# DLRM tower: embedding gather, compressed interaction network layers and top MLP

A Trainium2 kernel in raw Bass, and a series of changes to it. Each change is traced through the code, then its result is given.

The kernel works through eight tiles of 128 samples, the first and (except on SP) the last unrolled and the others in a `Fori` loop that each engine runs for itself. GPSIMD gathers embeddings, and SP stores them transposed in DRAM and reloads them broadcast as `x0_by_f` and `x0_by_g`. The vector engine multiplies the two for layer 1 and makes `products` for layer 2. The tensor engine runs the matmuls, and the scalar and vector engines read PSUM. Later work per tile is cut into numbered steps that share PSUM banks, run one tile behind, and drain through the list `END`; explicit semaphore counts order everything across engines.

## The inputs

The reference program's inputs, by name, type and shape:

~~~text
dense_ctx: float32 [1024, 16]
ids: int32 [1024, 24]
tbl_0: float32 [125000, 16]
tbl_1: float32 [1000, 16]
tbl_2: float32 [1000, 16]
tbl_3: float32 [1000, 16]
tbl_4: float32 [1250, 16]
tbl_5: float32 [12500, 16]
tbl_6: float32 [1250, 16]
tbl_7: float32 [12500, 16]
tbl_8: float32 [125000, 16]
tbl_9: float32 [1250, 16]
tbl_10: float32 [1000, 16]
tbl_11: float32 [12500, 16]
tbl_12: float32 [12500, 16]
tbl_13: float32 [1000, 16]
tbl_14: float32 [12500, 16]
tbl_15: float32 [1250, 16]
tbl_16: float32 [1000, 16]
tbl_17: float32 [1250, 16]
tbl_18: float32 [125000, 16]
tbl_19: float32 [12500, 16]
tbl_20: float32 [125000, 16]
tbl_21: float32 [1250, 16]
tbl_22: float32 [12500, 16]
tbl_23: float32 [1000, 16]
W_top1: float32 [208, 512]
b_top1: float32 [512]
W_top2: float32 [512, 256]
b_top2: float32 [256]
W_top3: float32 [256, 1]
L0_rec_W0: float32 [576, 64]
L0_rec_W1: float32 [1536, 64]
L0_rec_W2: float32 [1536, 64]
~~~

## The kernel

This version passes the check below.

~~~python
from contextlib import ExitStack
import numpy as np
import concourse.bass as bass
from concourse import mybir
F32 = mybir.dt.float32
F32R = mybir.dt.float32r
I32 = mybir.dt.int32
ALU = mybir.AluOpType
ACT = mybir.ActivationFunctionType
P = 128
BATCH, FEATURES, DIM, HIDDEN = 1024, 24, 16, 64
TILES = BATCH // P
CHUNK = 512
PAIR = 2 * CHUNK
COLUMNS = DIM * P
FB, HB = 8, 16
NI, NJ = FEATURES // FB, HIDDEN // HB
RING = 4
GROUP = P // DIM
GROUPS = P // GROUP
BATCHES = 4
PER_BATCH = GROUPS // BATCHES
HALF_F = FEATURES // 2
BLOCK = (HALF_F + 1) * GROUP
TOP1, TOP2 = 512, 256
N_DENSE = 16
M1, M2 = TOP1 // P, TOP2 // P
def dlrm_cin_tower(nc, ids, tables, w0, w0_mirror, w1, w2, top1, top1_bias, top2, top2_bias, top3,
                   dense_t, identity, select_h, same_sample, out):
    with ExitStack() as ctx:
        def sb(name, shape, dtype=F32):
            return ctx.enter_context(nc.sbuf_tensor(name, shape, dtype))
        def ps(name, shape):
            return ctx.enter_context(nc.psum_tensor(name, shape, F32))
        def sem(name):
            return ctx.enter_context(nc.semaphore(name))
        x0_rows = nc.dram_tensor("x0_rows", [TILES, (FEATURES + FB) * DIM, P], F32, kind="Internal").ap()
        x0_groups = nc.dram_tensor("x0_groups", [TILES, P, DIM, FEATURES], F32, kind="Internal").ap()
        x0_f = x0_rows.rearrange("s (f d) b -> s f (d b)", d=DIM)
        ids_all = sb("ids_all", [P, TILES, FEATURES], I32)
        ids_tile = sb("ids_tile", [P, FEATURES], I32)
        embedded = sb("embedded", [P, FEATURES * DIM])
        x0_t = sb("x0_t", [P, NI, P])
        x0_by_f = sb("x0_by_f", [P, 2, NI, PAIR])
        x0_by_g = sb("x0_by_g", [P, 2, NI, PAIR])
        x1_split = sb("x1_split", [P, 2, PAIR], F32R)
        products = sb("products", [P, RING, NI, PAIR])
        embedded_df = sb("embedded_df", [P, DIM, FEATURES])
        x2 = sb("x2", [HIDDEN, P, DIM])
        grouped_x2 = sb("grouped_x2", [P, GROUPS, HIDDEN])
        grouped_x0 = sb("grouped_x0", [P, GROUPS, FEATURES])
        block_x0 = sb("block_x0", [P, GROUPS, 1 + FEATURES, GROUP])
        inter = sb("inter", [P, HALF_F, P])
        z23 = sb("z23", [P, BATCH])
        z1_a = sb("z1_a", [P, CHUNK])
        z1 = sb("z1", [P, BATCH])
        z1_dense = sb("z1_dense", [HIDDEN + N_DENSE, BATCH])
        z1_upper = sb("z1_upper", [HIDDEN, P])
        z3_upper = sb("z3_upper", [HIDDEN, P])
        w0_sb = sb("w0_sb", [P, NI, HIDDEN])
        w1_sb = sb("w1_sb", [P, NJ, NI, HIDDEN])
        w2_sb = sb("w2_sb", [P, HALF_F, HIDDEN])
        top1_z1_dense = sb("top1_z1_dense", [HIDDEN + N_DENSE, TOP1])
        top1_z23 = sb("top1_z23", [P, TOP1])
        top2_sb = sb("top2_sb", [P, M1, TOP2])
        top3_sb = sb("top3_sb", [P, M2])
        bias1 = sb("bias1", [P, M1])
        bias2 = sb("bias2", [P, M2])
        ident = sb("ident", [P, P])
        select = sb("select", [P, NJ, P], F32R)
        sample_mask = sb("sample_mask", [P, GROUP])
        hidden1 = sb("hidden1", [P, M1, P])
        hidden2 = sb("hidden2", [P, M2, P])
        y_row = sb("y_row", [1, BATCH])
        x1_by_h = ps("x1_by_h", [P, 2, PAIR])
        x1_ps = ps("x1_ps", [P, CHUNK])
        x2_ps = ps("x2_ps", [P, CHUNK])
        group_ps = ps("group_ps", [P, 2, CHUNK])
        select_f32 = hidden1[:]
        w0_mirror_sb = hidden2[:].rearrange("p m b -> p (m b)")[:, 0:NI * HIDDEN].rearrange("p (i o) -> p i o", i=NI)
        ids_loaded = sem("ids_loaded")
        loaded = sem("loaded")
        ids_ready = sem("ids_ready")
        gathered = [sem(f"gathered_{i}") for i in range(NI)]
        x0_transposed = sem("x0_transposed")
        x0_t_copied = sem("x0_t_copied")
        x0_permuted = sem("x0_permuted")
        x0_stored = sem("x0_stored")
        head_loaded = [sem(f"head_loaded_{i}") for i in range(NI)]
        by_f_loaded = [[sem(f"by_f_loaded_{c}_{i}") for i in range(NI)] for c in range(2)]
        by_g_loaded = [sem("by_g_loaded_0"), sem("by_g_loaded_1")]
        x0_grouped = sem("x0_grouped")
        w0_ready = sem("w0_ready")
        select_ready = sem("select_ready")
        squares_made = sem("squares_made")
        x1_made = sem("x1_made")
        x1_high = sem("x1_high")
        x1_low = sem("x1_low")
        x1_spread = sem("x1_spread")
        products_made = sem("products_made")
        products_used = sem("products_used")
        x2_copied = sem("x2_copied")
        block_ready = sem("block_ready")
        z1_step = sem("z1_step")
        step_made = sem("step_made")
        step_copied = sem("step_copied")
        z1_moved, z1_added = sem("z1_moved"), sem("z1_added")
        z3_moved, z3_added = sem("z3_moved"), sem("z3_added")
        stored = sem("stored")
        pe_passed, pool_passed = sem("pe_passed"), sem("pool_passed")
        PLACES = (("T0", "T1"), ("T2", "T3"), ("I0", "I1"), ("I2", "I3"), ("Z",),
                  ("A0", "A1"), ("A2", "A3"), ("B0", "B1"), ("Y",))
        STEPS = tuple(name for place in PLACES for name in place)
        OFFSET = {name: n for n, name in enumerate(STEPS)}
        LAST = TILES - 1
        END = tuple((LAST - 1 if before else LAST, name) for before, names in (
            (True, "A0 A1 A2 A3"), (False, "T0 T1 T2 T3 I0 I1 I2 I3"), (True, "B0"), (False, "Z"),
            (True, "B1"), (False, "A0 A1 A2 A3"), (True, "Y"), (False, "B0 B1 Y")) for name in names.split())
        END_FIRST = len(STEPS) * (LAST - 1) + OFFSET["A0"]
        END_NUMBER = {step: END_FIRST + n for n, step in enumerate(END)}
        STEPS_MADE = END_FIRST + len(END)
        END_BANKS = [group_ps[:, (END_FIRST + n) % 2, :] for n in range(2)] + [
            x1_by_h[:, j, u * CHUNK:(u + 1) * CHUNK] for j in range(2) for u in range(2)]
        def in_end(s, name):
            return isinstance(s, int) and (s, name) in END_NUMBER
        def step_number(s, name):
            return END_NUMBER[s, name] if in_end(s, name) else len(STEPS) * s + OFFSET[name]
        def step_bank(s, name):
            if in_end(s, name):
                return END_BANKS[(END_NUMBER[s, name] - END_FIRST) % len(END_BANKS)]
            return group_ps[:, OFFSET[name] % 2, :]
        def x0_bank(s):
            return group_ps[:, 0, :] if isinstance(s, int) and s == 1 else x1_ps
        LOADED = 16 * 15
        block = ctx.enter_context(nc.Block())
        @block.sync
        def _(sp):
            sp.dma_start(ids_all[:], ids.rearrange("s p f -> p s f")).then_inc(ids_loaded, 16)
            for dst, src in (
                (ident[:], identity), (w0_sb[:], w0), (w0_mirror_sb, w0_mirror),
                (select_f32, select_h), (w1_sb[:], w1), (sample_mask[:], same_sample),
                (w2_sb[:], w2), (top1_z1_dense[0:HIDDEN, :], top1[0:HIDDEN, :]),
                (top1_z23[:], top1[HIDDEN:3 * HIDDEN, :]),
                (top1_z1_dense[HIDDEN:, :], top1[3 * HIDDEN:, :]),
                (top2_sb[:], top2.rearrange("(k p) n -> p k n", p=P)), (top3_sb[:], top3),
                (bias1[:], top1_bias), (bias2[:], top2_bias), (z1_dense[HIDDEN:, :], dense_t),
            ):
                sp.dma_start(dst, src).then_inc(loaded, 16)
            def load_by_f(s, c, i):
                sp.dma_start(x0_by_f[:, c, i, :],
                             x0_f[s, FB * i:FB * i + FB, c * PAIR:(c + 1) * PAIR].unsqueeze(0)
                             .broadcast_to([HB, FB, PAIR])).then_inc(by_f_loaded[c][i], 16)
            def load_by_g(s, c, i):
                sp.dma_start(x0_by_g[:, c, i, :],
                             x0_f[s, FB * i:FB * i + HB, c * PAIR:(c + 1) * PAIR].unsqueeze(1)
                             .broadcast_to([HB, FB, PAIR])).then_inc(by_g_loaded[c], 16)
            def load_head_by_f(i):
                sp.dma_start(x0_by_f[:, 0, i, :],
                             x0_f[0, FB * i:FB * i + FB, 0:PAIR].unsqueeze(0)
                             .broadcast_to([HB, FB, PAIR])).then_inc(head_loaded[i], 16)
            def load_head_by_g(i, half):
                f = FB * ((i + half) % NI)
                sp.dma_start(x0_by_g[half * P // 2:(half + 1) * P // 2, 0, i, :],
                             x0_f[0, f:f + FB, 0:PAIR].unsqueeze(1)
                             .broadcast_to([FB, FB, PAIR])).then_inc(head_loaded[i], 16)
            for i in range(NI):
                sp.wait_ge(x0_t_copied, i + 1)
                sp.dma_start(x0_rows[0, i * P:(i + 1) * P, :], x0_t[:, i, :]).then_inc(x0_stored, 16)
                if i == 0:
                    sp.dma_start(x0_rows[0, FEATURES * DIM:, :], x0_t[:, 0, :]).then_inc(x0_stored, 16)
                sp.wait_ge(x0_stored, 32 + 16 * i)
                load_head_by_g((i - 1) % NI, 1)
                load_head_by_f(i)
                load_head_by_g(i, 0)
            for i in range(NI):
                load_by_f(0, 1, i)
                load_by_g(0, 1, i)
            sp.wait_ge(x0_permuted, 1)
            sp.dma_start(x0_groups[0], embedded_df[:]).then_inc(x0_stored, 16)
            with sp.Fori(1, TILES) as s:
                sp.wait_ge(x0_t_copied, s + NI)
                sp.dma_start(x0_rows[s, 0:FEATURES * DIM, :].rearrange("(i p) b -> p i b", p=P),
                             x0_t[:]).then_inc(x0_stored, 16)
                sp.dma_start(x0_rows[s, FEATURES * DIM:, :], x0_t[:, 0, :]).then_inc(x0_stored, 16)
                sp.wait_ge(x0_permuted, s + 1)
                sp.dma_start(x0_groups[s], embedded_df[:]).then_inc(x0_stored, 16)
                sp.wait_ge(x0_stored, 48 * s + 80)
                for c in range(2):
                    sp.wait_ge(x1_made, 2 * s - 1 + c)
                    for i in range(NI):
                        load_by_g(s, c, i)
                    sp.wait_ge(products_made, 8 * s - 4 + 4 * c)
                    for i in range(NI):
                        load_by_f(s, c, i)
        @block.gpsimd
        def _(pool):
            def copy_ids(s):
                nc.gpsimd.tensor_copy(ids_tile[:], ids_all[:, s, :]).then_inc(ids_ready, 1)
                pool.wait_ge(ids_ready, s + 1)
                pool.sem_inc(pool_passed, 1)
            def gather(features):
                for f in features:
                    nc.gpsimd.indirect_dma_start(
                        out=embedded[:, f * DIM:(f + 1) * DIM], out_offset=None, in_=tables[f],
                        in_offset=bass.IndirectOffsetOnAxis(ap=ids_tile[:, f:f + 1], axis=0),
                    ).then_inc(gathered[f // FB], 16)
            def sum_d(s, c):
                part = x1_split[:, c, :].bitcast(F32)
                total = z1[:, bass.ts(s, P)]
                pool.wait_ge(x1_high, 4 * s + 2 * c + 2)
                pool.wait_ge(x1_low, 4 * s + 2 * c + 2)
                done = 7 * s + 3 * c
                if not (isinstance(s, int) and s + c == 0):
                    pool.wait_ge(z1_step, done)
                nc.gpsimd.tensor_tensor(z1_a[:], part[:, 0:CHUNK], part[:, CHUNK:PAIR],
                                        ALU.add).then_inc(z1_step, 1)
                pool.wait_ge(z1_step, done + 1)
                nc.gpsimd.tensor_tensor(z1_a[:, 0:2 * P], z1_a[:, 0:2 * P], z1_a[:, 2 * P:4 * P],
                                        ALU.add).then_inc(z1_step, 1)
                pool.wait_ge(z1_step, done + 2)
                if c == 0:
                    nc.gpsimd.tensor_tensor(total, z1_a[:, 0:P], z1_a[:, P:2 * P],
                                            ALU.add).then_inc(z1_step, 1)
                else:
                    nc.gpsimd.tensor_tensor(z1_a[:, 0:P], z1_a[:, 0:P], z1_a[:, P:2 * P],
                                            ALU.add).then_inc(z1_step, 1)
                    pool.wait_ge(z1_step, done + 3)
                    nc.gpsimd.tensor_tensor(total, total, z1_a[:, 0:P], ALU.add).then_inc(z1_step, 1)
            half = FEATURES // 2
            pool.wait_ge(ids_loaded, 16)
            copy_ids(0)
            gather(range(FEATURES))
            pool.wait_ge(x0_transposed, NI)
            pool.wait_ge(x0_permuted, 1)
            copy_ids(1)
            gather(range(FEATURES))
            sum_d(0, 0)
            with pool.Fori(1, TILES - 1) as s:
                pool.wait_ge(x0_transposed, s + NI)
                pool.wait_ge(x0_permuted, s + 1)
                copy_ids(s + 1)
                gather(range(half))
                sum_d(s - 1, 1)
                gather(range(half, FEATURES))
                sum_d(s, 0)
            sum_d(TILES - 2, 1)
            sum_d(TILES - 1, 0)
            sum_d(TILES - 1, 1)
        @block.tensor
        def _(pe):
            def transpose_x0(s):
                for i in range(NI):
                    pe.wait_ge(gathered[i], 16 * FB * s + 16 * FB)
                    mm = nc.tensor.transpose(x0_bank(s)[:, i * P:(i + 1) * P], embedded[:, i * P:(i + 1) * P],
                                             ident[:])
                mm.then_inc(x0_transposed, 1)
            def layer1(s, c):
                for i in range(NI):
                    pe.wait_ge(squares_made, 2 * NI * s + NI * c + i + 1)
                    for u in range(2):
                        mm = nc.tensor.matmul(x1_ps[u * HIDDEN:(u + 1) * HIDDEN, :], w0_sb[:, i, :],
                                              x0_by_g[:, c, i, u * CHUNK:(u + 1) * CHUNK],
                                              start=(i == 0), stop=(i == NI - 1))
                mm.then_inc(x1_made, 1)
            def spread_x1(s, c, j):
                n = 8 * s + 4 * c + j
                if not (isinstance(s, int) and n < 2):
                    pe.wait_ge(products_made, n - 1)
                if j == 0:
                    pe.wait_ge(x1_high, 4 * s + 2 * c + 2)
                    pe.wait_ge(x1_low, 4 * s + 2 * c + 2)
                for u in range(2):
                    cols = slice(u * CHUNK, (u + 1) * CHUNK)
                    mm = nc.tensor.matmul(x1_by_h[:, j % 2, cols], select[:, j, :], x1_split[:, c, cols],
                                          start=True, stop=True)
                mm.then_inc(x1_spread, 1)
            def layer2(s, c, j):
                pe.wait_ge(products_made, 8 * s + 4 * c + j + 1)
                if j == 0 and not (isinstance(s, int) and 2 * s + c == 0):
                    pe.wait_ge(x2_copied, 4 * s + 2 * c)
                for i in range(NI):
                    for u in range(2):
                        mm = nc.tensor.matmul(x2_ps[u * HIDDEN:(u + 1) * HIDDEN, :], w1_sb[:, j, i, :],
                                              products[:, j % RING, i, u * CHUNK:(u + 1) * CHUNK],
                                              start=(j == 0 and i == 0), stop=(j == NJ - 1 and i == NI - 1))
                mm.then_inc(products_used, 1)
            def transpose_groups(bank, s, k):
                if k == 0:
                    pe.wait_ge(x2_copied, 4 * s + 4)
                pe.sem_inc(pe_passed, 1)
                columns = x2[:].rearrange("r (g b) d -> r g (b d)", b=GROUP)
                for n in range(PER_BATCH):
                    mm = nc.tensor.transpose(bank[:, n * HIDDEN:(n + 1) * HIDDEN],
                                             columns[:, k * PER_BATCH + n, :], ident[0:HIDDEN, 0:HIDDEN])
                return mm
            def interact_groups(bank, s, k):
                pe.wait_ge(block_ready, 8 * s + 9)
                for n in range(PER_BATCH):
                    g = k * PER_BATCH + n
                    nc.tensor.matmul(bank[0:HIDDEN, n * BLOCK:(n + 1) * BLOCK],
                                     grouped_x2[:, g, :], block_x0[:, g, 0:1 + HALF_F, :],
                                     start=True, stop=True)
                    mm = nc.tensor.matmul(bank[HIDDEN:P, n * BLOCK + GROUP:(n + 1) * BLOCK],
                                          grouped_x2[:, g, :], block_x0[:, g, 1 + HALF_F:, :],
                                          start=True, stop=True)
                return mm
            def sum_z3(bank):
                for k in range(HALF_F):
                    half = k % 2
                    mm = nc.tensor.matmul(bank[half * HIDDEN:(half + 1) * HIDDEN, 0:P], w2_sb[:, k, :],
                                          inter[:, k, :], start=(k < 2), stop=(k >= HALF_F - 2))
                return mm
            def mlp1(bank, s, m):
                cols, units = bass.ts(s, P), slice(m * P, (m + 1) * P)
                if m == 0:
                    pe.wait_ge(z1_added, s + 1)
                    pe.wait_ge(z3_added, s + 1)
                nc.tensor.matmul(bank[:, 0:P], top1_z1_dense[:, units], z1_dense[:, cols],
                                 start=True, stop=False)
                return nc.tensor.matmul(bank[:, 0:P], top1_z23[:, units], z23[:, cols],
                                        start=False, stop=True)
            def mlp2(bank, m):
                for k in range(M1):
                    mm = nc.tensor.matmul(bank[:, 0:P], top2_sb[:, k, m * P:(m + 1) * P], hidden1[:, k, :],
                                          start=(k == 0), stop=(k == M1 - 1))
                return mm
            def mlp3(bank):
                for k in range(M2):
                    mm = nc.tensor.matmul(bank[0:1, 0:P], top3_sb[:, k:k + 1], hidden2[:, k, :],
                                          start=(k == 0), stop=(k == M2 - 1))
                return mm
            def step(s, name):
                number, bank, m = step_number(s, name), step_bank(s, name), int(name[1:] or 0)
                if in_end(s, name):
                    needed = {"I": f"T{m}", "Z": "I3", "B": "A3", "Y": "B1"}.get(name[0])
                    copied = [step_number(s, needed) + 3] if needed else []
                    if number < END_FIRST + 2:
                        copied.append(number + 1)
                    elif number >= END_FIRST + len(END_BANKS):
                        copied.append(number - len(END_BANKS) + 3)
                    if copied:
                        pe.wait_ge(step_copied, max(copied))
                else:
                    pe.wait_ge(step_copied, number + (2 if name in ("Z", "B0", "Y") else 1))
                if name[0] == "T":
                    mm = transpose_groups(bank, s, m)
                elif name[0] == "I":
                    mm = interact_groups(bank, s, m)
                elif name == "Z":
                    mm = sum_z3(bank)
                elif name[0] == "A":
                    mm = mlp1(bank, s, m)
                elif name[0] == "B":
                    mm = mlp2(bank, m)
                else:
                    mm = mlp3(bank)
                mm.then_inc(step_made, 1)
            def steps(s, place):
                if not (isinstance(s, int) and s == 0):
                    for name in PLACES[place]:
                        step(s - 1, name)
            def tile(s, last=False):
                first = isinstance(s, int) and s == 0
                spread_x1(s, 0, 2)
                if not first and not last:
                    transpose_x0(s + 1)
                if not first:
                    layer2(s - 1, 1, 3)
                if not first and not last:
                    pe.wait_ge(x0_t_copied, s + 1 + NI)
                layer1(s, 1)
                steps(s, 0)
                spread_x1(s, 0, 3)
                if first:
                    transpose_x0(1)
                layer2(s, 0, 0)
                steps(s, 1)
                layer2(s, 0, 1)
                steps(s, 2)
                spread_x1(s, 1, 0)
                spread_x1(s, 1, 1)
                layer2(s, 0, 2)
                steps(s, 3)
                spread_x1(s, 1, 2)
                layer2(s, 0, 3)
                steps(s, 4)
                if first:
                    pe.wait_ge(x0_t_copied, 1 + NI)
                elif not last:
                    layer1(s + 1, 0)
                spread_x1(s, 1, 3)
                layer2(s, 1, 0)
                if first:
                    layer2(0, 1, 1)
                    layer1(1, 0)
                    layer2(0, 1, 2)
                    spread_x1(1, 0, 0)
                    spread_x1(1, 0, 1)
                elif last:
                    for j in range(1, NJ):
                        layer2(s, 1, j)
                else:
                    steps(s, 5)
                    layer2(s, 1, 1)
                    steps(s, 6)
                    spread_x1(s + 1, 0, 0)
                    spread_x1(s + 1, 0, 1)
                    steps(s, 7)
                    layer2(s, 1, 2)
                    steps(s, 8)
            pe.wait_ge(loaded, LOADED)
            for i, bank in enumerate((x1_ps, x2_ps, group_ps[:, 0, :])):
                pe.wait_ge(gathered[i], 16 * FB)
                nc.tensor.transpose(bank[:, 0:P], embedded[:, i * P:(i + 1) * P], ident[:]
                                    ).then_inc(x0_transposed, 1)
            pe.wait_ge(w0_ready, 1)
            pe.wait_ge(x0_t_copied, 1)
            layer1(0, 0)
            pe.wait_ge(select_ready, 1)
            spread_x1(0, 0, 0)
            spread_x1(0, 0, 1)
            tile(0)
            with pe.Fori(1, TILES - 1) as s:
                tile(s)
            tile(TILES - 1, last=True)
            for s, name in END:
                step(s, name)
        @block.vector
        def _(dve):
            def square(s, c):
                head = isinstance(s, int) and s + c == 0
                if not head:
                    dve.wait_ge(by_g_loaded[c], 48 * s + 48 * c)
                for i in range(NI):
                    if head:
                        dve.wait_ge(head_loaded[i], 48)
                    else:
                        dve.wait_ge(by_f_loaded[c][i], 16 * s + 16 * c)
                    nc.vector.tensor_tensor(x0_by_g[:, c, i], x0_by_f[:, c, i], x0_by_g[:, c, i],
                                            ALU.mult).then_inc(squares_made, 1)
            def product(s, c, j):
                n = 8 * s + 4 * c + j
                dve.wait_ge(x1_spread, n + 1)
                if not (isinstance(s, int) and n < RING):
                    dve.wait_ge(products_used, n + 1 - RING)
                spread = x1_by_h[:, j % 2, :].unsqueeze(1).broadcast_to([P, NI, PAIR])
                nc.vector.tensor_tensor(products[:, j % RING], x0_by_f[:, c], spread,
                                        ALU.mult).then_inc(products_made, 1)
            def low_part(s, c):
                for u in range(2):
                    dve.wait_ge(x1_high, 4 * s + 2 * c + 1 + u)
                    here, there = slice(u * HIDDEN, (u + 1) * HIDDEN), slice((1 - u) * HIDDEN, (2 - u) * HIDDEN)
                    cols = slice(u * CHUNK, (u + 1) * CHUNK)
                    nc.vector.tensor_tensor(x1_split[there, c, cols], x1_ps[here, :], x1_split[here, c, cols],
                                            ALU.subtract).then_inc(x1_low, 1)
            def add_z1(s):
                dve.wait_ge(z1_moved, s + 1)
                nc.vector.tensor_tensor(z1_dense[0:HIDDEN, bass.ts(s, P)], z1[0:HIDDEN, bass.ts(s, P)],
                                        z1_upper[:], ALU.add).then_inc(z1_added, 1)
            def add_z3(s):
                dve.wait_ge(z3_moved, s + 1)
                nc.vector.tensor_tensor(z23[HIDDEN:P, bass.ts(s, P)], step_bank(s, "Z")[0:HIDDEN, 0:P],
                                        z3_upper[:], ALU.add).then_inc(z3_added, 1)
            def tile(s, last=False):
                for c in range(2):
                    nxt = (s, 1) if c == 0 else None if last else (s + 1, 0)
                    product(s, c, 0)
                    late = isinstance(s, int) and (s, c) == (0, 1)
                    if nxt and not late:
                        square(*nxt)
                    product(s, c, 1)
                    if c == 1 and not late:
                        add_z1(s - 1)
                        add_z3(s - 1)
                    product(s, c, 2)
                    if late:
                        square(*nxt)
                    elif nxt:
                        low_part(*nxt)
                    product(s, c, 3)
                    if late:
                        low_part(*nxt)
            dve.wait_ge(loaded, LOADED)
            nc.vector.tensor_tensor(w0_sb[HIDDEN:P], w0_sb[HIDDEN:P], w0_mirror_sb[HIDDEN:P],
                                    ALU.add).then_inc(w0_ready, 1)
            nc.vector.tensor_copy(select[:], select_f32).then_inc(select_ready, 1)
            square(0, 0)
            low_part(0, 0)
            tile(0)
            with dve.Fori(1, TILES - 1) as s:
                tile(s)
            tile(TILES - 1, last=True)
            add_z1(TILES - 1)
            add_z3(TILES - 1)
        @block.scalar
        def _(act):
            def copy_x0(s):
                for i in range(NI):
                    act.wait_ge(gathered[i], 16 * FB * s + 16 * FB)
                act.wait_ge(x0_stored, 48 * s + 32)
                nc.scalar.activation(embedded_df[:], embedded[:].rearrange("p (f d) -> p d f", d=DIM),
                                     ACT.Copy).then_inc(x0_permuted, 1)
                act.wait_ge(x0_transposed, s + NI)
                nc.scalar.activation(x0_t[:], x0_bank(s)[:, 0:NI * P].rearrange("p (i b) -> p i b", i=NI),
                                     ACT.Copy).then_inc(x0_t_copied, 1)
            def high_part(s, c):
                act.wait_ge(x1_made, 2 * s + c + 1)
                if not (isinstance(s, int) and s == 0):
                    act.wait_ge(z1_step, 7 * s - 4 + 4 * c)
                    act.wait_ge(x1_spread, 8 * s - 4 + 4 * c)
                for u in range(2):
                    rows, cols = slice(u * HIDDEN, (u + 1) * HIDDEN), slice(u * CHUNK, (u + 1) * CHUNK)
                    nc.scalar.activation(x1_split[rows, c, cols], x1_ps[rows, :],
                                         ACT.Copy).then_inc(x1_high, 1)
            def copy_x2(s, c):
                act.wait_ge(products_used, 8 * s + 4 * c + 4)
                if c == 0 and not (isinstance(s, int) and s == 0):
                    act.wait_ge(step_made, step_number(s - 1, "T3") + 1)
                for u in range(2):
                    d0, dims = 8 * c + 4 * u, CHUNK // P
                    nc.scalar.activation(x2[:, :, d0:d0 + dims].rearrange("r b d -> r d b"),
                                         x2_ps[u * HIDDEN:(u + 1) * HIDDEN, :].rearrange("r (d b) -> r d b", d=dims),
                                         ACT.Copy).then_inc(x2_copied, 1)
            def block_diagonal(s, samples):
                act.wait_ge(x0_grouped, 16 * s + 16)
                for b in samples:
                    nc.scalar.activation(block_x0[:, :, 1:, b], grouped_x0[:], ACT.Copy,
                                         scale=sample_mask[:, b:b + 1]).then_inc(block_ready, 1)
            def load_groups(s, first=False):
                act.wait_ge(x0_stored, 48 * s + 80)
                if not first:
                    act.wait_ge(block_ready, 8 * s + 1)
                act.dma_start(grouped_x0[:], x0_groups[s].rearrange("(g b) d f -> (b d) g f", b=GROUP)
                              ).then_inc(x0_grouped, 16)
            def copy_groups(bank, s, k):
                return nc.scalar.activation(grouped_x2[:, k * PER_BATCH:(k + 1) * PER_BATCH, :],
                                            bank[:, 0:PER_BATCH * HIDDEN].rearrange(
                                                "p (n r) -> p n r", n=PER_BATCH), ACT.Copy)
            def copy_interactions(bank, s, k):
                first = k * PER_BATCH * GROUP
                block = bank[:, 0:PER_BATCH * BLOCK].rearrange("p (n t b) -> p t n b", n=PER_BATCH, b=GROUP)
                nc.scalar.activation(
                    z23[0:HIDDEN, bass.ds(s * P + first, PER_BATCH * GROUP)].rearrange(
                        "p (n b) -> p n b", n=PER_BATCH), block[0:HIDDEN, 0], ACT.Copy)
                return nc.scalar.activation(
                    inter[:, :, first:first + PER_BATCH * GROUP].rearrange("p t (n b) -> p t n b", n=PER_BATCH),
                    block[:, 1:], ACT.Copy)
            def move_z1(s):
                act.wait_ge(z1_step, 7 * s + 7)
                if not (isinstance(s, int) and s == 0):
                    act.wait_ge(z1_added, s)
                nc.scalar.activation(z1_upper[:], z1[HIDDEN:P, bass.ts(s, P)], ACT.Copy).then_inc(z1_moved, 1)
            def move_z3(bank, s):
                if not (isinstance(s, int) and s == 0):
                    act.wait_ge(z3_added, s)
                nc.scalar.activation(z3_upper[:], bank[HIDDEN:P, 0:P], ACT.Copy).then_inc(z3_moved, 1)
                act.wait_ge(z3_moved, s + 1)
                act.sem_inc(step_copied, 1)
            def relu(to, bank, bias, m):
                return nc.scalar.activation(to[:, m, :], bank[:, 0:P], ACT.Relu, bias=bias[:, m:m + 1])
            def copy_step(s, name):
                bank, m = step_bank(s, name), int(name[1:] or 0)
                act.wait_ge(step_made, step_number(s, name) + 1)
                if name[0] == "T":
                    copy_groups(bank, s, m).then_inc(step_copied, 1)
                elif name[0] == "I":
                    copy_interactions(bank, s, m).then_inc(step_copied, 1)
                elif name == "Z":
                    move_z3(bank, s)
                elif name[0] == "A":
                    relu(hidden1, bank, bias1, m).then_inc(step_copied, 1)
                elif name[0] == "B":
                    relu(hidden2, bank, bias2, m).then_inc(step_copied, 1)
                else:
                    nc.scalar.activation(y_row[:, bass.ts(s, P)], bank[0:1, 0:P],
                                         ACT.Copy).then_inc(step_copied, 1)
            def copies(s, place):
                if not (isinstance(s, int) and s == 0):
                    for name in PLACES[place]:
                        copy_step(s - 1, name)
            def tile(s, last=False):
                first = isinstance(s, int) and s == 0
                load_groups(s, first)
                if not first:
                    if not last:
                        copy_x0(s + 1)
                    copy_x2(s - 1, 1)
                high_part(s, 1)
                if first:
                    copy_x0(1)
                copies(s, 0)
                copies(s, 1)
                copies(s, 2)
                copies(s, 3)
                if not first:
                    move_z1(s - 1)
                copy_x2(s, 0)
                copies(s, 4)
                block_diagonal(s, range(GROUP // 2))
                if not last:
                    high_part(s + 1, 0)
                block_diagonal(s, range(GROUP // 2, GROUP))
                if not last:
                    copies(s, 5)
                    copies(s, 6)
                    copies(s, 7)
                    copies(s, 8)
            act.wait_ge(loaded, LOADED)
            act.sem_inc(step_copied, 2)
            nc.scalar.activation(block_x0[:, :, 0, :], sample_mask[:].unsqueeze(1).broadcast_to([P, GROUPS, GROUP]),
                                 ACT.Copy).then_inc(block_ready, 1)
            for i, bank in enumerate((x1_ps, x2_ps, group_ps[:, 0, :])):
                act.wait_ge(x0_transposed, i + 1)
                nc.scalar.activation(x0_t[:, i, :], bank[:, 0:P], ACT.Copy).then_inc(x0_t_copied, 1)
            nc.scalar.activation(embedded_df[:], embedded[:].rearrange("p (f d) -> p d f", d=DIM),
                                 ACT.Copy).then_inc(x0_permuted, 1)
            high_part(0, 0)
            tile(0)
            with act.Fori(1, TILES - 1) as s:
                tile(s)
            tile(TILES - 1, last=True)
            copy_x2(LAST, 1)
            move_z1(LAST)
            for s, name in END:
                copy_step(s, name)
            act.wait_ge(step_copied, STEPS_MADE + 2)
            act.dma_start(out.rearrange("b o -> o b"), y_row[:]).then_inc(stored, 16)
            act.wait_ge(stored, 16)
def constants():
    identity = np.eye(P, dtype=np.float32)
    select_h = np.zeros((2, HIDDEN, NJ, HB, FB), np.float32)
    for j in range(NJ):
        for h in range(HB):
            select_h[:, HB * j + h, j, h, :] = 1.0
    same_sample = np.repeat(np.eye(GROUP, dtype=np.float32), DIM, axis=0)
    return identity, select_h.reshape(P, NJ, P), same_sample
def kernel(**inputs):
    import concourse.bacc as bacc
    from concourse.bass_utils import run_bass_kernel_spmd
    x = {k: np.asarray(v) for k, v in inputs.items()}
    identity, select_h, same_sample = constants()
    w0 = x["L0_rec_W0"].reshape(FEATURES, FEATURES, HIDDEN)
    w0_rows = np.stack([np.roll(w0, -FB * i, axis=1)[FB * i:FB * i + FB, 0:HB] for i in range(NI)])
    w0_back = np.stack([np.roll(w0, -FB * i, axis=0)[0:HB, FB * i:FB * i + FB] for i in range(NI)])
    w0_back[:, 0:FB] = 0.0
    arrays = {
        "ids": x["ids"].reshape(TILES, P, FEATURES),
        "w0": w0_rows.transpose(2, 1, 0, 3).reshape(P, NI, HIDDEN),
        "w0_mirror": w0_back.transpose(1, 2, 0, 3).reshape(P, NI, HIDDEN),
        "w1": x["L0_rec_W1"].reshape(NI, FB, NJ, HB, HIDDEN).transpose(3, 1, 2, 0, 4).reshape(P, NJ, NI, HIDDEN),
        "w2": x["L0_rec_W2"].reshape(2, HALF_F, HIDDEN, HIDDEN).transpose(0, 2, 1, 3).reshape(P, HALF_F, HIDDEN),
        "top1": x["W_top1"], "top1_bias": x["b_top1"].reshape(M1, P).T,
        "top2": x["W_top2"], "top2_bias": x["b_top2"].reshape(M2, P).T,
        "top3": x["W_top3"].reshape(M2, P).T, "dense_t": x["dense_ctx"].T,
        "identity": identity, "select_h": select_h, "same_sample": same_sample,
    }
    names = [f"tbl_{f}" for f in range(FEATURES)]
    arrays.update({n: x[n] for n in names})
    arrays = {f"in_{k}": np.ascontiguousarray(v) for k, v in arrays.items()}
    nc = bacc.Bacc("TRN2", target_bir_lowering=False, num_devices=1)
    aps = {k[3:]: nc.dram_tensor(k, v.shape, mybir.dt.from_np(v.dtype), kind="ExternalInput").ap()
           for k, v in arrays.items()}
    out = nc.dram_tensor("out_y", (BATCH, 1), F32, kind="ExternalOutput").ap()
    dlrm_cin_tower(nc, aps["ids"], [aps[n] for n in names], aps["w0"], aps["w0_mirror"], aps["w1"],
                   aps["w2"], aps["top1"], aps["top1_bias"], aps["top2"], aps["top2_bias"], aps["top3"],
                   aps["dense_t"], aps["identity"], aps["select_h"], aps["same_sample"], out)
    result = run_bass_kernel_spmd(nc, [arrays], core_ids=[0])
    return result.results[0]["out_y"]
~~~

## The check

Each version is built for the chip and then run in the instruction-level simulator with its race detector on. The run must end, and the outputs must be finite and agree with the reference within bounds. A version can fail by a data race (a PSUM bank conflict among them), a semaphore race, a deadlock, NaN or inf, wrong values, a read of memory that it has not written, or a refusal by the build. The simulator fills memory that was never written with NaN and refuses most reads of bytes that still belong to an earlier tile.

## Change 1, to the kernel above

~~~diff
--- before.py
+++ after.py
@@ -87,7 +87,7 @@
         x0_permuted = sem("x0_permuted")
         x0_stored = sem("x0_stored")
         head_loaded = [sem(f"head_loaded_{i}") for i in range(NI)]
-        by_f_loaded = [[sem(f"by_f_loaded_{c}_{i}") for i in range(NI)] for c in range(2)]
+        by_f_loaded = [sem("by_f_loaded_0"), sem("by_f_loaded_1")]
         by_g_loaded = [sem("by_g_loaded_0"), sem("by_g_loaded_1")]
         x0_grouped = sem("x0_grouped")
         w0_ready = sem("w0_ready")
@@ -149,7 +149,7 @@
             def load_by_f(s, c, i):
                 sp.dma_start(x0_by_f[:, c, i, :],
                              x0_f[s, FB * i:FB * i + FB, c * PAIR:(c + 1) * PAIR].unsqueeze(0)
-                             .broadcast_to([HB, FB, PAIR])).then_inc(by_f_loaded[c][i], 16)
+                             .broadcast_to([HB, FB, PAIR])).then_inc(by_f_loaded[c], 16)
             def load_by_g(s, c, i):
                 sp.dma_start(x0_by_g[:, c, i, :],
                              x0_f[s, FB * i:FB * i + HB, c * PAIR:(c + 1) * PAIR].unsqueeze(1)
@@ -255,8 +255,12 @@
                                              ident[:])
                 mm.then_inc(x0_transposed, 1)
             def layer1(s, c):
+                head = isinstance(s, int) and s + c == 0
+                if not head:
+                    pe.wait_ge(squares_made, 2 * s + c + NI)
                 for i in range(NI):
-                    pe.wait_ge(squares_made, 2 * NI * s + NI * c + i + 1)
+                    if head:
+                        pe.wait_ge(squares_made, i + 1)
                     for u in range(2):
                         mm = nc.tensor.matmul(x1_ps[u * HIDDEN:(u + 1) * HIDDEN, :], w0_sb[:, i, :],
                                               x0_by_g[:, c, i, u * CHUNK:(u + 1) * CHUNK],
@@ -428,16 +432,10 @@
         @block.vector
         def _(dve):
             def square(s, c):
-                head = isinstance(s, int) and s + c == 0
-                if not head:
-                    dve.wait_ge(by_g_loaded[c], 48 * s + 48 * c)
-                for i in range(NI):
-                    if head:
-                        dve.wait_ge(head_loaded[i], 48)
-                    else:
-                        dve.wait_ge(by_f_loaded[c][i], 16 * s + 16 * c)
-                    nc.vector.tensor_tensor(x0_by_g[:, c, i], x0_by_f[:, c, i], x0_by_g[:, c, i],
-                                            ALU.mult).then_inc(squares_made, 1)
+                dve.wait_ge(by_f_loaded[c], 48 * s + 48 * c)
+                dve.wait_ge(by_g_loaded[c], 48 * s + 48 * c)
+                nc.vector.tensor_tensor(x0_by_g[:, c], x0_by_f[:, c], x0_by_g[:, c],
+                                        ALU.mult).then_inc(squares_made, 1)
             def product(s, c, j):
                 n = 8 * s + 4 * c + j
                 dve.wait_ge(x1_spread, n + 1)
@@ -484,7 +482,10 @@
             nc.vector.tensor_tensor(w0_sb[HIDDEN:P], w0_sb[HIDDEN:P], w0_mirror_sb[HIDDEN:P],
                                     ALU.add).then_inc(w0_ready, 1)
             nc.vector.tensor_copy(select[:], select_f32).then_inc(select_ready, 1)
-            square(0, 0)
+            for i in range(NI):
+                dve.wait_ge(head_loaded[i], 48)
+                nc.vector.tensor_tensor(x0_by_g[:, 0, i], x0_by_f[:, 0, i], x0_by_g[:, 0, i],
+                                        ALU.mult).then_inc(squares_made, 1)
             low_part(0, 0)
             tile(0)
             with dve.Fori(1, TILES - 1) as s:
~~~

The change gives each column half one `by_f_loaded` semaphore in place of three, squares all `NI` blocks in one vector instruction outside the head, and rewrites the `squares_made` wait in `layer1`. Two things are to be checked: whether `by_f_loaded[c]` at `48 * s + 48 * c` means all three of that half's loads have landed, and whether `2 * s + c + NI` counts exactly through the square `layer1(s, c)` reads.

Half 1 of tile 0 gets three `load_by_f(0, 1, i)`, half 0 of tile 0 gets none because its loads count on `head_loaded`, and every later tile adds three per half at 16 each. Through tile `s` that makes `48 * s + 48 * c`. SP issues a half's next `load_by_f` loads behind `sp.wait_ge(products_made, 8 * s - 4 + 4 * c)`, the count of `product(s - 1, c, 3)`, which stands after `square(s - 1, c)` on the vector queue. The Trainium skill, page "DMA: Bandwidth & Descriptors", warns that a later transfer can fill an earlier one's count. Here the wait asks for everything issued so far, so all three loads have landed.

The head adds 3 to `squares_made`, one per block, matching the `i + 1` waits of `layer1(0, 0)`. Each later `square` adds one, in the order (0, 1), (1, 0), (1, 1), so `square(s, c)` brings the count to `3 + 2 * s + c`. `layer1(0, 1)` waits for 4 and `layer1(1, 0)` for 5. That single instruction writes all of `x0_by_g[:, c]`, so the count covers every block read.

Verdict: it passes the check.

Result: the version passed the check.

## Change 2, to the kernel above

~~~diff
--- before.py
+++ after.py
@@ -114,7 +114,7 @@
         OFFSET = {name: n for n, name in enumerate(STEPS)}
         LAST = TILES - 1
         END = tuple((LAST - 1 if before else LAST, name) for before, names in (
-            (True, "A0 A1 A2 A3"), (False, "T0 T1 T2 T3 I0 I1 I2 I3"), (True, "B0"), (False, "Z"),
+            (True, "A0 A1 A2"), (False, "T0 T1 T2 T3"), (True, "A3"), (False, "I0 I1 I2 I3"), (True, "B0"), (False, "Z"),
             (True, "B1"), (False, "A0 A1 A2 A3"), (True, "Y"), (False, "B0 B1 Y")) for name in names.split())
         END_FIRST = len(STEPS) * (LAST - 1) + OFFSET["A0"]
         END_NUMBER = {step: END_FIRST + n for n, step in enumerate(END)}
@@ -129,6 +129,8 @@
             if in_end(s, name):
                 return END_BANKS[(END_NUMBER[s, name] - END_FIRST) % len(END_BANKS)]
             return group_ps[:, OFFSET[name] % 2, :]
+        def rows_gathered(s, parity):
+            return 8 * FB * (s + 2 - parity)
         def x0_bank(s):
             return group_ps[:, 0, :] if isinstance(s, int) and s == 1 else x1_ps
         LOADED = 16 * 15
~~~

The change moves step `A3` of the last tile but one behind `T0` to `T3` of the last tile in `END`, and adds a helper, `rows_gathered`, that nothing calls. Two things are to be checked: whether every renumbered step finds its `END_BANKS` bank emptied of its earlier contents, and whether `B0` of tile `LAST - 1` still waits until `A3` has been copied into `hidden1`.

`END_FIRST` is 16 * 6 + 9 = 105. `A0` to `A2` of tile `LAST - 1` now hold positions 0 to 2, `T0` to `T3` hold 3 to 6, `A3` holds 7, and the rest keep theirs. PE and ACT both walk `END` in this order. `step_copied` starts at 2 and gains one per copy, so step n is copied at n + 3. From position 6 a step waits for at least `number - len(END_BANKS) + 3`, the copy of its bank's previous holder. Positions 0 and 1 wait for `number + 1`, two steps back in `group_ps`. Positions 2 to 5 take `x1_by_h`, whose last product PE awaited in `layer2(s, 1, 3)`. `Z` stays at 13, and `A0` at 15 waits on `z3_added` before position 19 reuses that bank. Every bank is empty in time.

`B0` of tile `LAST - 1` is number 117. Its `needed` step `A3` is number 112 and gives 115; the bank gives 114, and `max(copied)` takes 115. ACT copies in list order, so 115 includes `A0` to `A3` in `hidden1`. The helper `rows_gathered` is never called.

Verdict: it passes the check.

Result: the version passed the check.

## Change 3, to the kernel above

~~~diff
--- before.py
+++ after.py
@@ -255,8 +255,12 @@
                                              ident[:])
                 mm.then_inc(x0_transposed, 1)
             def layer1(s, c):
+                head = isinstance(s, int) and s + c == 0
+                if not head:
+                    pe.wait_ge(squares_made, 2 * s + c + NI)
                 for i in range(NI):
-                    pe.wait_ge(squares_made, 2 * NI * s + NI * c + i + 1)
+                    if head:
+                        pe.wait_ge(squares_made, i + 1)
                     for u in range(2):
                         mm = nc.tensor.matmul(x1_ps[u * HIDDEN:(u + 1) * HIDDEN, :], w0_sb[:, i, :],
                                               x0_by_g[:, c, i, u * CHUNK:(u + 1) * CHUNK],
~~~

The change makes `layer1` wait once on `squares_made`, for `2 * s + c + NI`, outside the head, and keeps a wait per block for the head; `square` is left as it was. Two things are to be checked: whether that count is reached only after all `NI` blocks of `x0_by_g[:, c]` are squared, and whether the head's `i + 1` waits match the increments of `square(0, 0)`.

`square(s, c)` loops `for i in range(NI)` and puts `.then_inc(squares_made, 1)` on each of three instructions. The vector queue holds `square(0, 0)`, `low_part(0, 0)`, `product(0, 0, 0)`, then `square(0, 1)`. The count is 3 after the head and becomes 4, 5 and 6 as blocks 0, 1 and 2 of `x0_by_g[:, 1]` are written. `layer1(0, 1)` waits for `2 * s + c + NI` = 0 + 1 + 3 = 4 and then issues the matmuls of all three blocks.

Count 4 covers block 0 alone. The wait just before it on the tensor queue, in `spread_x1(0, 0, 2)`, asks `products_made` for 1, which `product(0, 0, 0)` gives ahead of these squares. The matmul with `i` = 1 therefore reads `x0_by_g[:, 1, 1]` while the vector engine may still be writing that block in place, which is a data race.

At the head, `layer1(0, 0)` waits for 1, 2 and 3 and `square(0, 0)` gives exactly those, one per block. That place holds; the first break is in the other half of the same tile.

Verdict: it fails with a data race.

Result: the version failed with a data race.

~~~text
RaceCondition: Single-core race (core 0)
READ(x0_by_g) without proper synchronization with prior op WRITE(x0_by_g) which is DVE instruction #10, but this READ is only synchronized with DVE instructions through #9.
Prior Instruction I-1274 : DVE TensorTensor wait:S[by_f_loaded_1_1]>=16 out=[dt.float32@x0_by_g_set+4096:[[6144, 128], [1, 1024]]] in=[dt.float32@x0_by_f_set+4096:[[6144, 128], [1, 1024]], dt.float32@x0_by_g_set+4096:[[6144, 128], [1, 1024]]] op=AluOpType.mult  update:S[squares_made]++1
Current Instruction I-547 :  PE Matmult out=[dt.float32@x1_ps_set:[[512, 64], [1, 512]]] in=[dt.float32@x0_by_g_set+4096:[[6144, 128], [1, 512]], dt.float32@w0_sb_set+64:[[192, 128], [1, 64]]] start_tensor_calc=False stop_tensor_calc=False tile_size=(128, 64) tile_position=(0, 0) 
~~~

## Change 4, on top of change 1

~~~diff
--- before.py
+++ after.py
@@ -482,10 +482,7 @@
             nc.vector.tensor_tensor(w0_sb[HIDDEN:P], w0_sb[HIDDEN:P], w0_mirror_sb[HIDDEN:P],
                                     ALU.add).then_inc(w0_ready, 1)
             nc.vector.tensor_copy(select[:], select_f32).then_inc(select_ready, 1)
-            for i in range(NI):
-                dve.wait_ge(head_loaded[i], 48)
-                nc.vector.tensor_tensor(x0_by_g[:, 0, i], x0_by_f[:, 0, i], x0_by_g[:, 0, i],
-                                        ALU.mult).then_inc(squares_made, 1)
+            square(0, 0)
             low_part(0, 0)
             tile(0)
             with dve.Fori(1, TILES - 1) as s:
~~~

The change replaces the head's three per-block squares, each behind a `head_loaded[i]` wait, with one call of `square(0, 0)`. Two things are to be checked: whether the increments of `squares_made` available before `low_part(0, 0)` satisfy every wait in `layer1(0, 0)`, and whether the waits inside `square(0, 0)` cover the head loads into `x0_by_f[:, 0]` and `x0_by_g[:, 0]`.

`square(0, 0)` is one vector instruction and adds 1 to `squares_made`. `layer1(0, 0)` takes its head branch and waits for 1, 2 and 3. The next increment, `square(0, 1)`, stands behind `low_part(0, 0)`, which waits for `x1_high`; `high_part(0, 0)` raises that after `x1_made`, and `layer1(0, 0)` raises `x1_made` after its third block. The count stops at 1 where 2 is needed, which would be a deadlock.

Something is met sooner. The waits in `square(0, 0)` are `by_f_loaded[0]` and `by_g_loaded[0]` at `48 * s + 48 * c` = 0, passed at once. The head loads count on `head_loaded[i]`, and the deleted lines were the waits on it. After `loaded` reaches 240 the vector engine has only two short instructions before the square. From that same count the loads need a transpose, a copy into `x0_t`, a store to `x0_rows` and its completion, `sp.wait_ge(x0_stored, 32 + 16 * i)`. The Trainium skill, page "DMA: Bandwidth & Descriptors", puts about 2 µs of fixed cost on each DMA. The square, ahead of `low_part` on its queue, reads `x0_by_f[:, 0]` while it is still unwritten.

Verdict: it reads memory that it has not written, or goes out of bounds.

Result: the version read memory that it had not written, or went out of bounds.

~~~text
RuntimeError: Attempt to read data for sbuf tensor x0_by_f (id: 10) accessed memory that's uninitialized
~~~
